# A change to a kernel

A Trainium2 kernel in Tile. Each change is traced through the code before it is run; then its result is given, and at the end why.

## The kernel

This version passes the check below. Parts that the changes do not touch are left out, as marked.

~~~python
import math
from contextlib import ExitStack
import concourse.bass as bass
import concourse.tile as tile
from concourse import mybir
from concourse.masks import make_identity
from concourse._compat import with_exitstack
F32 = mybir.dt.float32
F16 = mybir.dt.float16
BF16 = mybir.dt.bfloat16
I32 = mybir.dt.int32
AF = mybir.ActivationFunctionType
ALU = mybir.AluOpType
AX = mybir.AxisListType
PSUM = bass.MemoryType.PSUM
P = 128
PACK = 8
BITS = 4
MAXQ = 15
EPS = 1e-5
CB = 512
@with_exitstack
def general_block(
    ctx: ExitStack, tc, x, wqkv, bqkv, wo, bo, g_qw, g_sc, g_qz, g_idx, u_qw, u_sc, u_qz, u_idx,
    d_qw, d_sc, d_qz, d_idx, out, xt, ident,
):
    nc = tc.nc
    B, S, H = x.shape
    D = wo.shape[0]
    INTER = g_qw.shape[1]
    NTOK = B * S
    TB = 512
    NB = NTOK // TB
    TPB = TB // P
    KC = H // P
    FC = (INTER + P - 1) // P
    NCB = (INTER + CB - 1) // CB
    FPB = CB // P
    QT = S // P
    BPS = S // TB
    ISD = 1.0 / math.sqrt(D)
    def fw(fc):
        return min(P, INTER - fc * P)
    of = out.flatten_outer_dims()
    const = ctx.enter_context(tc.tile_pool(name="g_const", bufs=1))
    xnp = ctx.enter_context(tc.tile_pool(name="g_xnp", bufs=2))
    small = ctx.enter_context(tc.tile_pool(name="g_small", bufs=4))
    ps_mm = ctx.enter_context(tc.tile_pool(name="g_ps_mm", bufs=2, space=PSUM))
    ps_acc = ctx.enter_context(tc.tile_pool(name="g_ps_acc", bufs=2, space=PSUM))
    ps_tr = ctx.enter_context(tc.tile_pool(name="g_ps_tr", bufs=2, space=PSUM))
    wg = {}
    wu = {}
    for n in range(NCB):
        w = min(CB, INTER - n * CB)
        for kc in range(KC):
            wg[kc, n] = const.tile([P, w], F32, tag=f"wg{kc}_{n}", name=f"wg{kc}_{n}")
            wu[kc, n] = const.tile([P, w], F32, tag=f"wu{kc}_{n}", name=f"wu{kc}_{n}")
    wd = [const.tile([P, H], F32, tag=f"wd{fc}", name=f"wd{fc}") for fc in range(FC)]
    hG = [
        const.tile([P, min(4, FC - 4 * g), TB], F32, tag=f"hG{g}", name=f"hG{g}") for g in range((FC + 3) // 4)
    ]
    hT = [hG[fc // 4][:, fc % 4, :] for fc in range(FC)]
    wqkv_sb = const.tile([P, KC, 3 * D], F32, tag="wqkv", name="wqkv_sb")
    wo_sb = const.tile([P, H], F32, tag="wo", name="wo_sb")
    bo_sb = const.tile([P, H], F32, tag="bo", name="bo_sb")
    bqk_sb = const.tile([P, 2], F32, tag="bqk", name="bqk_sb")
    bv_sb = const.tile([P, D], F32, tag="bv", name="bv_sb")
    def norm_t(blk):
        mv = small.tile([P, TPB, 2], F32, tag="mv", name=f"mv_{blk}")
        for i in range(TPB):
            st = small.tile([P, 6], F32, tag="st", name=f"st_{blk}_{i}")
            nc.vector.bn_stats(st, xt[blk * TPB + i])
            nc.vector.bn_aggr(mv[:, i, :], st)
        ve = small.tile([P, TPB], F32, tag="ve", name=f"ve_{blk}")
        nc.vector.tensor_scalar(ve, mv[:, :, 1], EPS, None, ALU.add)
        sd = small.tile([P, TPB], F32, tag="sd", name=f"sd_{blk}")
        nc.scalar.activation(sd, ve, AF.Sqrt)
        r0 = small.tile([P, TPB], F32, tag="r0", name=f"r0_{blk}")
        nc.vector.reciprocal(r0, sd)
        t = small.tile([P, TPB], F32, tag="t", name=f"t_{blk}")
        nc.vector.tensor_mul(t, r0, r0)
        nc.vector.tensor_mul(t, t, ve)
        nc.vector.tensor_scalar(t, t, -0.5, 1.5, ALU.mult, ALU.add)
        r = small.tile([P, TPB], F32, tag="r", name=f"r_{blk}")
        nc.vector.tensor_mul(r, r0, t)
        xnT = xnp.tile([P, KC, TB], F32, tag="xnT", name=f"xnT_{blk}")
        for i in range(TPB):
            xn = xnp.tile([P, H], F32, tag="xn", name=f"xn_{blk}_{i}")
            nc.vector.tensor_scalar(
                xn, xt[blk * TPB + i], mv[:, i, 0:1], r[:, i : i + 1], ALU.subtract, ALU.mult
            )
            pt = ps_tr.tile([P, KC, P], F32, tag="tr", name=f"pt_{blk}_{i}")
            for kc in range(KC):
                nc.tensor.transpose(pt[:, kc, :], xn[:, kc * P : (kc + 1) * P], ident)
            nc.vector.tensor_copy(xnT[:, :, i * P : (i + 1) * P], pt)
        return xnT
    def gate_up(blk, xnT, dq=None):
        for fc in range(FC):
            w = fw(fc)
            n, c = fc // FPB, (fc % FPB) * P
            gu = ps_mm.tile([P, 2 * TB], F32, tag="mm", name=f"gu_{blk}_{fc}")
# ... lines 102 to 112 left out
            sg = xnp.tile([P, TB], F32, tag="sg", name=f"sg_{blk}_{fc}")
            nc.scalar.activation(sg[:w], gu[:w, 0:TB], AF.Silu)
            nc.vector.tensor_mul(hT[fc][:w], sg[:w], gu[:w, TB : 2 * TB])
    def down(blk, store):
        for i in range(TPB):
            t = blk * TPB + i
            po = ps_acc.tile([P, H], F32, tag="acc", name=f"po_{blk}_{i}")
# ... lines 120 to 131 left out
    GW = {"g": (0, g_sc, g_qz, g_idx), "u": (32, u_sc, u_qz, u_idx), "d": (64, d_sc, d_qz, d_idx)}
    NG = {k: v[1].shape[0] for k, v in GW.items()}
    NP = 64 + NG["d"]
    with tc.tile_pool(name="g_dqc", bufs=1) as dqc, tc.tile_pool(name="g_dqp", bufs=2) as dqp:
        s_all = dqc.tile([NP, INTER], F32, tag="s_all", name="s_all")
        z_all = dqc.tile([NP, INTER], BF16, tag="z_all", name="z_all")
        oh = dqc.tile([NP, INTER], F32, tag="oh", name="oh")
        ohb = dqc.tile([NP, INTER], BF16, tag="ohb", name="ohb")
        sh = dqc.tile([P, 1], I32, tag="sh", name="sh")
        with tc.tile_pool(name="g_prep", bufs=1) as prep:
            qz = prep.tile([NP, INTER // PACK], I32, tag="qz", name="qz")
            idx = prep.tile([NP, INTER], I32, tag="idx", name="idx")
            neg = prep.tile([NP, INTER], F32, tag="neg", name="neg")
            gno = prep.tile([NP, 1], I32, tag="gno", name="gno")
            gnf = prep.tile([NP, 1], F32, tag="gnf", name="gnf")
            ng = prep.tile([NP, 1], F32, tag="ng", name="ng")
            ng1 = prep.tile([NP, 1], F32, tag="ng1", name="ng1")
# ... lines 149 to 154 left out
            for p0, sc, zz, ix in GW.values():
                G, K = sc.shape[0], ix.shape[0]
# ... lines 157 to 176 left out
        def dequant(which, kc, c0, dest):
# ... lines 178 to 183 left out
            raw = dqp.tile([P, CB], I32, tag="raw", name=f"raw_{nm}", bufs=2)
# ... lines 185 to 190 left out
            q = dqp.tile([P, CB], I32, tag="q", name=f"q_{nm}", bufs=1)
# ... lines 192 to 194 left out
            ps = ps_tr.tile([P, CB], F32, tag="tr", name=f"ps_{nm}")
            pz = ps_acc.tile([P, CB], F32, tag="acc", name=f"pz_{nm}")
# ... lines 197 to 203 left out
            qd = dqp.tile([P, CB], F32, tag="qd", name=f"qd_{nm}", bufs=1)
            nc.vector.tensor_tensor(qd[:rows, :w], q[:rows, :w], pz[:rows, :w], ALU.subtract)
            nc.vector.tensor_tensor(dest[:rows], qd[:rows, :w], ps[:rows, :w], ALU.mult)
        def col_block(n):
            return [
                lambda which=which, kc=kc, wt=wt: dequant(which, kc, n * CB, wt[kc, n])
                for which, wt in (("g", wg), ("u", wu))
                for kc in range(KC)
            ]
# ... lines 213 to 221 left out
        for fc in range(FC):
            slots.setdefault(2 * fc + 1, []).append(lambda fc=fc: dequant("d", fc, 0, wd[fc]))
        def dq_slot(fc, half):
            for work in slots.get(2 * fc + half, []):
                work()
# ... lines 227 to 242 left out
    with tc.tile_pool(name="g_att", bufs=1) as att, tc.tile_pool(name="g_attp", bufs=2) as attp:
        for b in range(B):
            b0 = b * BPS
            qT, kT, v = [], [], []
            for j in range(BPS):
                xa = att_x[b0 + j]
                for nm, col, dst in (("q", 0, qT), ("k", 1, kT)):
                    pq = ps_acc.tile([P, TB], F32, tag="acc", name=f"p{nm}_{b}_{j}")
# ... lines 251 to 258 left out
                    tt = att.tile([P, TB], F32, tag=f"{nm}{j}", name=f"{nm}T_{b}_{j}")
                    nc.vector.tensor_scalar(tt, pq, bqk_sb[:, col : col + 1], None, ALU.add)
                    dst.append(tt)
                pv = ps_acc.tile([P, TPB, D], F32, tag="acc", name=f"pv_{b}_{j}")
# ... lines 263 to 271 left out
                vt = att.tile([P, TPB, D], F32, tag=f"v{j}", name=f"v_{b}_{j}")
# ... lines 273 to 275 left out
            def scores(i):
                sc = ps_mm.tile([P, S], F32, tag="mm", name=f"sc_{b}_{i}")
# ... lines 278 to 282 left out
                mx = small.tile([P, 1], F32, tag="mx", name=f"mx_{b}_{i}")
                nc.vector.tensor_reduce(mx, sc, AX.X, ALU.max)
                nmx = small.tile([P, 1], F32, tag="nmx", name=f"nmx_{b}_{i}")
                nc.vector.tensor_scalar(nmx, mx, -ISD, None, ALU.mult)
                pr = attp.tile([P, S], F32, tag="pr", name=f"pr_{b}_{i}")
                sm = small.tile([P, 1], F32, tag="sm", name=f"sm_{b}_{i}")
                nc.scalar.activation(pr, sc, AF.Exp, bias=nmx, scale=ISD, accum_out=sm)
                rs = small.tile([P, 1], F32, tag="rs", name=f"rs_{b}_{i}", bufs=QT)
# ... lines 291 to 294 left out
            def probs_t(i, pr):
                c = (i % TPB) * P
                for g in range(QT // 4):
                    pt = ps_tr.tile([P, 4, P], F32, tag="tr", name=f"ppt_{b}_{i}_{g}")
                    for kk in range(4):
                        kt = 4 * g + kk
                        nc.tensor.transpose(pt[:, kk, :], pr[:, kt * P : (kt + 1) * P], ident)
                    if g % 2:
                        nc.scalar.copy(hG[g][:, :, c : c + P], pt)
                    else:
                        nc.vector.tensor_copy(hG[g][:, :, c : c + P], pt)
            def attend(j, rss):
                po = ps_acc.tile([P, TB], F32, tag="acc", name=f"pav_{b}_{j}")
# ... lines 308 to 315 left out
                oT = attp.tile([P, TB], F32, tag="oT", name=f"oT_{b}_{j}")
                nc.vector.tensor_copy(oT, po)
                for i in range(TPB):
                    t = b * QT + j * TPB + i
                    pw = ps_acc.tile([P, H], F32, tag="acc", name=f"pw_{b}_{j}_{i}")
# ... lines 321 to 341 left out
SMIN, SMAX = 2.0**-14, 2.0**-6
XS = 2.0**10
HS = 2.0
QS = 2.0**4
WS = 2.0**10
OS = 2.0**-24
LNP = 14 * math.log(2.0)
class Fast:
    def __init__(self, tc, ins, out):
        self.tc, self.nc = tc, tc.nc
        (self.x, self.wqkv, self.bqkv, self.wo, self.bo, self.g_qw, self.g_sc, self.g_qz, self.g_idx,
         self.u_qw, self.u_sc, self.u_qz, self.u_idx, self.d_qw, self.d_sc, self.d_qz, self.d_idx) = ins
        self.out = out
        self.B, self.S, self.H = self.x.shape
        self.D = self.wo.shape[0]
        self.INTER = self.g_qw.shape[1]
        self.NTOK = self.B * self.S
        self.KC = self.H // P
        self.FC = (self.INTER + P - 1) // P
        self.GD = self.d_sc.shape[0]
        self.NU = self.NTOK // 512
        self.blocks = [(0, 128), (128, 128), (256, 256), (512, 512), (1024, self.INTER - 1024)]
    def hold(self, ins, anchor):
        if anchor is not None:
            self.tc.add_manual_dep(
                ins.ins, anchor.ins.name,
                mybir.DependencyInfo(mybir.DependencyClass.NoSync, mybir.DependencyReason.DATA),
                reason="order of issue",
            )
        return ins
    def fw(self, fc):
        return min(P, self.INTER - fc * P)
    def load_x(self, p, anchor=None):
        xf = self.x.flatten_outer_dims()
        ins = self.nc.sync.dma_start(
            self.xp[p], xf[2 * p * P : 2 * (p + 1) * P, :].rearrange("(t p) c -> p t c", p=P)
        )
        self.hold(ins, anchor)
    def before(self, const, ctx):
        nc, tc = self.nc, self.tc
        KC, FC, H, INTER, GD = self.KC, self.FC, self.H, self.INTER, self.GD
        FCP = FC * P
        xf = self.x.flatten_outer_dims()
        pre = ctx.enter_context(tc.tile_pool(name="pre", bufs=1))
        pps = ctx.enter_context(tc.tile_pool(name="pre_ps", bufs=1, space=PSUM))
        self.xp = [const.tile([P, 2, H], F32, tag=f"x{i}", name=f"x{i}") for i in range(self.NTOK // P // 2)]
        self.xt = [self.xp[i // 2][:, i % 2, :] for i in range(self.NTOK // P)]
        for i in range(4):
            eng = nc.sync if i % 2 == 0 else nc.scalar
            eng.dma_start(self.xt[i], xf[i * P : (i + 1) * P, :])
        flat = lambda s: s.rearrange("g c -> (g c)").rearrange("(p j) -> p j", p=P)
        ga = pre.tile([P, 2, KC], I32, name="ga")
        gd = pre.tile([32, INTER // 32], I32, name="gd")
        nc.gpsimd.dma_start(ga[:, 0, :], self.g_idx.rearrange("(p j) -> p j", p=P))
        nc.gpsimd.dma_start(ga[:, 1, :], self.u_idx.rearrange("(p j) -> p j", p=P))
        nc.gpsimd.dma_start(gd, self.d_idx.rearrange("(p j) -> p j", p=32))
        sc = pre.tile([P, 2, KC * INTER // P], F32, name="sc")
        nc.sync.dma_start(sc[:, 0, :], flat(self.g_sc))
        nc.sync.dma_start(sc[:, 1, :], flat(self.u_sc))
        nr = (GD - 1) * H // P
        self.sd = const.tile([P, 2, nr], F32, tag="sd", name="sd")
        for j in range(2):
            nc.sync.dma_start(self.sd[:, j, :], flat(self.d_sc[j : GD - 1 + j, :]))
        NP = 64 + GD
        self.gw = {"g": (0, KC), "u": (32, KC), "d": (64, GD)}
        self.raw0 = self.xp[7].bitcast(I32)
        self.s_all = [self.xp[5].rearrange("p t c -> p (t c)"), self.xp[6].rearrange("p t c -> p (t c)")]
        cut = self.s_all[0].shape[1]
        nc.vector.memset(self.s_all[1][:, INTER - cut : FCP - cut], SMAX)
        for kc in range(KC):
            self.load_raw([("g", kc, 0), ("u", kc, 0)], P, self.raw0[:, :, kc * P : (kc + 1) * P])
            if kc == 1:
                for k, s in (("g", self.g_sc), ("u", self.u_sc)):
                    p0, G = self.gw[k]
                    nc.sync.dma_start(self.s_all[0][p0 : p0 + G, :], s[:, :cut])
                    nc.sync.dma_start(self.s_all[1][p0 : p0 + G, : INTER - cut], s[:, cut:])
        self.ident = const.tile([P, P], F32, tag="ident", name="ident")
        make_identity(nc, self.ident)
        self.sh = const.tile([P, 1], I32, tag="sh", name="sh")
        nc.gpsimd.iota(self.sh, pattern=[[0, 1]], base=0, channel_multiplier=1)
        nc.vector.tensor_scalar(self.sh, self.sh, PACK - 1, 2, ALU.bitwise_and, ALU.logical_shift_left)
        self.qz = const.tile([NP, INTER // PACK], I32, tag="qz", name="qz")
        nc.vector.memset(self.qz, 0)
        for k, z in (("g", self.g_qz), ("u", self.u_qz), ("d", self.d_qz)):
            p0, G = self.gw[k]
            nc.gpsimd.dma_start(self.qz[p0 : p0 + G, : z.shape[1]], z)
        pl = pre.tile([P, 1], F32, name="pl")
        nc.vector.memset(pl, 0.0)
        nc.scalar.activation(pl, pl, AF.Silu)
        ea = pre.tile([P, 2, KC], I32, name="ea")
        ed = pre.tile([32, INTER // 32], I32, name="ed")
        nc.gpsimd.iota(ea, pattern=[[0, 2], [1, KC]], base=0, channel_multiplier=KC)
        nc.gpsimd.iota(ed, pattern=[[1, INTER // 32]], base=0, channel_multiplier=INTER // 32)
        nc.vector.tensor_scalar(ea, ea, 7, None, ALU.logical_shift_right)
        nc.vector.tensor_scalar(ed, ed, 7, None, ALU.logical_shift_right)
        bad = pre.tile([P, 6], F32, name="bad")
        nea = pre.tile([P, 2, KC], F32, name="nea")
        ned = pre.tile([32, INTER // 32], F32, name="ned")
        nc.vector.memset(bad, 0.0)
        nc.vector.tensor_tensor(nea, ga, ea, ALU.not_equal)
        nc.vector.tensor_tensor(ned, gd, ed, ALU.not_equal)
        nc.vector.tensor_reduce(bad[:, 0:1], nea, AX.XY, ALU.max)
        nc.vector.tensor_reduce(bad[:32, 1:2], ned, AX.X, ALU.max)
        lim = pre.tile([P, 4], F32, name="lim")
        for j, sv in enumerate((sc.rearrange("p j r -> p (j r)"), self.sd.rearrange("p j r -> p (j r)"))):
            sq = pre.tile([P, sv.shape[1]], F32, name=f"sq{j}")
            nc.vector.tensor_tensor(sq, sv, sv, ALU.mult)
            nc.vector.tensor_reduce(lim[:, j : j + 1], sq, AX.X, ALU.min)
            nc.vector.tensor_reduce(lim[:, 2 + j : 3 + j], sq, AX.X, ALU.max)
        nc.vector.tensor_scalar(bad[:, 2:4], lim[:, 0:2], SMIN * SMIN, None, ALU.is_lt)
        nc.vector.tensor_scalar(bad[:, 4:6], lim[:, 2:4], SMAX * SMAX, None, ALU.is_gt)
        b1 = pre.tile([P, 1], F32, name="b1")
        nc.vector.tensor_reduce(b1, bad, AX.X, ALU.max)
        ones = pre.tile([P, 1], F32, name="ones")
        nc.gpsimd.memset(ones, 1.0)
        pf = pps.tile([1, 1], F32, name="pf")
        nc.tensor.matmul(pf, b1, ones, start=True, stop=True)
        self.flag = const.tile([1, 1], I32, tag="flag", name="flag")
        nc.vector.tensor_copy(self.flag, pf)
        self.small = const
        self.mv0, self.y0 = self.norm_stats(0, "f0")
    def start(self, pool):
        nc = self.nc
        KC, FC, H, INTER, GD = self.KC, self.FC, self.H, self.INTER, self.GD
        mv, y = self.mv0, self.y0
        z, sel = self.zeros(pool)
        nb = pool.tile([P, 4], F32, name="nb")
        nc.vector.scalar_tensor_tensor(nb, mv[:, :, 0], -1.0, y, ALU.mult, ALU.mult)
        tr = [self.ps.tile([P, 512], F32, tag="gu", name=f"tr{kc}", bufs=4) for kc in range(KC)]
        for i in range(4):
            xn = self.ln.tile([P, H], F32, tag="xn", name=f"xn0_{i}")
            if i % 2:
                nc.vector.tensor_scalar(
                    xn, self.xt[i], mv[:, i, 0:1], y[:, i : i + 1], ALU.subtract, ALU.mult
                )
            else:
                nc.scalar.activation(
                    xn, self.xt[i], AF.Identity, bias=nb[:, i : i + 1], scale=y[:, i : i + 1]
                )
            for kc in range(KC):
                nc.tensor.transpose(
                    tr[kc][:, i * P : (i + 1) * P], xn[:, kc * P : (kc + 1) * P], self.ident
                )
        for kc in range(KC):
            nc.scalar.copy(self.xT0[:, kc, :], tr[kc])
            nc.vector.tensor_tensor(self.xT0[:, KC + kc, :], tr[kc], self.xT0[:, kc, :], ALU.subtract)
        pz = self.ps.tile([P, 2, 512], F32, tag="d", name="pz")
        for kc in range(KC):
            c = slice(kc * P, (kc + 1) * P)
            for j, p0 in enumerate((0, 32)):
                nc.tensor.matmul(
                    pz[:, j, c], sel[p0 : p0 + KC, kc, :], z[p0 : p0 + KC, 0:P],
                    start=(kc == 0), stop=True, skip_group_check=True,
                )
            q = pool.tile([P, 2, P], I32, tag="q", name=f"q0_{kc}", bufs=2)
            nc.vector.tensor_scalar(
                q, self.raw0[:, :, c], self.sh, MAXQ, ALU.logical_shift_right, ALU.bitwise_and
            )
            nc.vector.tensor_tensor(self.iw[kc, 0], q, pz[:, :, c], ALU.subtract)
        pst = self.ps.tile([P, 2, 512], F32, tag="d", name="pst")
        sT = pool.tile([P, 2, FC, KC], F32, name="sT")
        for h, p0 in ((0, 0), (1, 32)):
            for fc in range(FC):
                s, c = self.s_all[fc // 8], fc % 8 * P
                nc.tensor.transpose(
                    pst[:, h, fc * KC : (fc + 1) * KC], s[p0 : p0 + KC, c : c + P],
                    self.ident[p0 : p0 + KC, p0 : p0 + KC],
                )
            nc.vector.tensor_copy(
                sT[:, h], pst[:, h, 0 : FC * KC].rearrange("p (f k) -> p f k", k=KC)
            )
        nc.vector.reciprocal(self.rho, sT[:, :, :, 1:KC])
        nc.vector.tensor_tensor(self.rho, self.rho, sT[:, :, :, 0 : KC - 1], ALU.mult)
        nc.vector.tensor_scalar(self.sF[:, 0, :], sT[:, 0, :, KC - 1], 1.0 / XS, None, ALU.mult)
        nc.vector.tensor_scalar(self.sF[:, 1, :], sT[:, 1, :, KC - 1], HS / XS, None, ALU.mult)
        nr = (GD - 1) * H // P
        rr = pool.tile([P, nr], F32, name="rr")
        nc.vector.reciprocal(rr, self.sd[:, 1, :])
        nc.vector.tensor_tensor(rr, rr, self.sd[:, 0, :], ALU.mult)
        nc.sync.dma_start(self.rd_d, rr)
    def norm_stats(self, u, tag):
        nc = self.nc
        mv = self.small.tile([P, 4, 2], F32, tag="mv", name=f"mv_{tag}")
        for i in range(4):
            st = self.small.tile([P, 6], F32, tag="st", name=f"st_{tag}_{i}", bufs=2)
            nc.vector.bn_stats(st, self.xt[4 * u + i])
            nc.vector.bn_aggr(mv[:, i, :], st)
        ve = self.small.tile([P, 4], F32, tag="ve", name=f"ve_{tag}")
        nc.vector.tensor_scalar(ve, mv[:, :, 1], EPS, None, ALU.add)
        y = self.small.tile([P, 4], F32, tag="y", name=f"y_{tag}")
        yi = self.small.tile([P, 4], I32, tag="yi", name=f"yi_{tag}")
        t = self.small.tile([P, 4], F32, tag="t", name=f"t_{tag}")
        nc.vector.tensor_scalar(yi, ve.bitcast(I32), 1, None, ALU.logical_shift_right)
        nc.vector.tensor_scalar(y.bitcast(I32), yi, -1.0, float(0x5F3759DF), ALU.mult, ALU.add)
        nc.vector.tensor_scalar(ve, ve, -0.5, None, ALU.mult)
        for n in range(3):
            nc.vector.tensor_tensor(t, y, y, ALU.mult)
            nc.vector.tensor_tensor(t, t, ve, ALU.mult)
            nc.vector.scalar_tensor_tensor(y, t, 1.5, y, ALU.add, ALU.mult)
        nc.vector.tensor_scalar(y, y, XS, None, ALU.mult)
        return mv, y
    def norm_t(self, u, tag, xT):
        nc = self.nc
        mv, y = self.norm_stats(u, tag)
        for i in range(4):
            xn = self.ln.tile([P, self.H], F32, tag="xn", name=f"xn_{tag}_{i}")
            nc.vector.tensor_scalar(
                xn, self.xt[4 * u + i], mv[:, i, 0:1], y[:, i : i + 1], ALU.subtract, ALU.mult
            )
            hl = self.ln.tile([P, 2, self.H], F16, tag="hl", name=f"hl_{tag}_{i}")
            nc.scalar.copy(hl[:, 0, :], xn)
            nc.gpsimd.tensor_tensor(hl[:, 1, :], xn, hl[:, 0, :], ALU.subtract)
            nc.sync.dma_start(
                xT[:, :, i * P : (i + 1) * P], hl.rearrange("p a c -> p (a c)"), transpose=True
            )
    def zeros(self, pool):
        nc = self.nc
        KC, INTER, GD = self.KC, self.INTER, self.GD
        NP, W = 64 + GD, INTER // PACK
        z = pool.tile([NP, INTER], F16, name="z")
        zw = z.rearrange("g (c j) -> g j c", j=PACK)
        h = W // 2
        for c0 in (0, h):
            zi = self.f4.tile([NP, PACK, h], I32, tag="f4", name=f"zi_{c0}")
            for j in range(PACK):
                nc.vector.tensor_scalar(
                    zi[:, j, :], self.qz[:, c0 : c0 + h], BITS * j, MAXQ,
                    ALU.logical_shift_right, ALU.bitwise_and,
                )
            nc.scalar.activation(zw[:, :, c0 : c0 + h], zi, AF.Copy, bias=1.0)
        sel = pool.tile([32 + KC, KC, P], F16, name="sel")
        for k in ("g", "u"):
            p0, G = self.gw[k]
            nc.scalar.copy(
                sel[p0 : p0 + G],
                self.ident[p0 : p0 + G, p0 : p0 + G].unsqueeze(2).to_broadcast([G, G, P]),
            )
            nc.sync.dma_start(self.z_gu["gu".index(k)], z[p0 : p0 + G, :])
        p0, G = self.gw["d"]
        nc.sync.dma_start(self.z_d, z[p0 : p0 + G, : self.H])
        return z, sel
    def load_raw(self, parts, w, raw):
        nc = self.nc
        for j, (k, kc, c0) in enumerate(parts):
            qw = {"g": self.g_qw, "u": self.u_qw, "d": self.d_qw}[k]
            ncol = qw.shape[1]
            rows = min(P, qw.shape[0] * PACK - kc * P)
            nc.sync.dma_start(
                raw[:rows, j, :w],
                bass.AP(
                    tensor=qw.tensor,
                    offset=qw.offset + kc * (P // PACK) * ncol + c0,
                    ap=[[ncol, rows // PACK], [0, PACK], [1, w]],
                ),
            )
    def unpack(self, parts, w, dest, pool):
# ... lines 598 to 600 left out
        k, kc, c0 = parts[0]
        rows = min(P, {"d": self.INTER}.get(k, self.H) - kc * P)
        raw = pool.tile([P, 2, CB], I32, tag="raw", name=f"raw_{nm}", bufs=3)
        z = pool.tile([P, 2, CB], F16, tag="zb", name=f"zb_{nm}", bufs=3)
# ... lines 605 to 611 left out
        q = pool.tile([P, 2, CB], I32, tag="q", name=f"q_{nm}", bufs=2)
        q16 = pool.tile([P, 2, CB], F16, tag="q16", name=f"q16_{nm}", bufs=2)
        nc.vector.tensor_scalar(
            q[:rows, :n, :w], raw[:rows, :n, :w], self.sh[:rows], MAXQ,
            ALU.logical_shift_right, ALU.bitwise_and,
        )
        nc.scalar.copy(q16[:rows, :n, :w], q[:rows, :n, :w])
        return nc.vector.tensor_tensor(
            dest[:rows], q16[:rows, :n, :w], z[:rows, :n, :w], ALU.subtract
        )
    def after(self, ctx):
        nc, tc = self.nc, self.tc
        KC, FC, H, INTER, GD, D = self.KC, self.FC, self.H, self.INTER, self.GD, self.D
        base = ctx.enter_context(tc.tile_pool(name="base", bufs=1))
        self.small = ctx.enter_context(tc.tile_pool(name="small", bufs=2))
        self.ln = ctx.enter_context(tc.tile_pool(name="ln", bufs=2))
        self.ff = ctx.enter_context(tc.tile_pool(name="ff", bufs=3))
        self.f4 = ctx.enter_context(tc.tile_pool(name="f4", bufs=2))
        self.xTp = ctx.enter_context(tc.tile_pool(name="xTp", bufs=2))
        self.qkp = ctx.enter_context(tc.tile_pool(name="qkp", bufs=3))
        self.ps = ctx.enter_context(tc.tile_pool(name="ps", bufs=2, space=PSUM))
        NU = self.NU
        self.wq = base.tile([P, 2, KC, 3 * D], F16, tag="wq", name="wq")
        self.woh = base.tile([P, 2, H], F16, tag="woh", name="woh")
        self.bo_sb = base.tile([P, H], F32, tag="bo", name="bo_sb")
        self.bqk = base.tile([P, 2], F32, tag="bqk", name="bqk")
        self.bv = base.tile([P, D], F32, tag="bv", name="bv")
        self.scl = base.tile([P, 1], F32, tag="scl", name="scl")
        self.gam = base.tile([P, 1], F32, tag="gam", name="gam")
        self.sd9 = base.tile([P, H], F32, tag="sd9", name="sd9")
        iwd2 = [
            base.tile([P, min(2, FC - f), H], F16, tag=f"iwd{f}", name=f"iwd{f}")
# ... lines 644 to 647 left out
        self.iw = {}
        for n, (c0, w) in reversed(list(enumerate(self.blocks))):
            for kc in range(KC):
                self.iw[kc, n] = base.tile([P, 2, w], F16, tag=f"iw{kc}_{n}", name=f"iw{kc}_{n}")
        self.rho = base.tile([P, 2, FC, KC - 1], F32, tag="rho", name="rho")
        self.sF = base.tile([P, 2, FC], F32, tag="sF", name="sF")
        self.xT0 = base.tile([P, 2 * KC, 512], F16, tag="xT0", name="xT0")
        self.z_gu = self.dram.tile([2, KC, INTER], F16, name="z_gu")
        self.z_d = self.dram.tile([GD, H], F16, name="z_d")
        self.rd_d = self.dram.tile([P, (GD - 1) * H // P], F32, name="rd_d")
        self.rd = base.tile([P, GD - 1, H], F32, tag="rd", name="rd")
        xT = {("f", 0): self.xT0}
        def norm(k, u, t=None):
            t = t if t is not None else self.xTp.tile([P, 2 * KC, 512], F16, tag="xT", name=f"xT_{k}{u}")
            self.norm_t(u, f"{k}{u}", t)
            xT[k, u] = t
        rd_row = self.rd_d.rearrange("p j -> (p j)")
        def load_rd(g):
            nc.sync.dma_start(
                self.rd[:, g : g + 3, :].rearrange("p g c -> p (g c)"),
                rd_row[g * H : (g + 3) * H].partition_broadcast(P),
            )
        with tc.tile_pool(name="dq", bufs=1, side="right") as dq:
            self.start(dq)
            def dq_block(n):
                c0, w = self.blocks[n]
                for kc in range(KC):
                    self.last = self.unpack([("g", kc, c0), ("u", kc, c0)], w, self.iw[kc, n], dq)
            def dq_down(f):
                self.unpack([("d", fc, 0) for fc in range(f, min(f + 2, FC))], H, self.iwd2[f // 2], dq)
            def hook0(fc):
# ... lines 679 to 683 left out
                if fc == 1:
                    self.load_x(2, self.last)
                    self.load_x(3, self.last)
                    self.hold(
                        nc.sync.dma_start(self.sd9, self.d_sc[GD - 1, :].partition_broadcast(P)), self.last
                    )
                    nc.vector.tensor_scalar(self.sd9, self.sd9, 0.5 / HS, None, ALU.mult)
                if fc % 2 == 0 and fc + 2 < FC:
                    dq_down(fc + 2)
                if fc in (1, 4):
                    load_rd(fc + 2)
                if fc in (0, 1, 4):
                    dq_block({0: 2, 1: 3, 4: 4}[fc])
            self.ffn(0, xT["f", 0], "a", hook0)
            norm("f", 1)
        with tc.tile_pool(name="wp", bufs=1, side="right") as wp:
            self.load_x(4, self.last)
            self.load_x(5, self.last)
            self.load_x(6, self.last)
            self.load_x(7, self.last)
            wts = self.weights(wp)
            self.ffn(1, xT["f", 1], "a", lambda fc: next(wts) if fc in (1, 5, 7) else None)
            norm("f", 2)
        with tc.tile_pool(name="att", bufs=2, side="right") as self.att:
            self.ffn(2, xT["f", 2], "a")
            norm("f", 3)
            self.ffn(3, xT["f", 3], "a")
            norm("a", 0)
            self.qkv(0, xT["a", 0])
            norm("a", 1, self.xT0)
            self.qkv(1, xT["a", 1])
            norm("a", 2)
            S, A = self.scores, self.attend
# ... lines 717 to 741 left out
    def ffn(self, u, xT, ph, hook=None):
        nc = self.nc
        KC, FC, H, GD = self.KC, self.FC, self.H, self.GD
        pd = []
        for p in range(2):
            pd.append(self.ps.tile([P, 2, H], F32, tag="d", name=f"pd_{ph}{u}_{p}"))
        for fc in range(FC):
# ... lines 749 to 752 left out
            gu = [self.ps.tile([P, 512], F32, tag="gu", name=f"gu{h}_{nm}", bufs=4) for h in range(2)]
# ... lines 754 to 770 left out
            sg = self.ff.tile([P, 512], F32, tag="sg", name=f"sg_{nm}")
# ... lines 772 to 775 left out
            hh = self.ff.tile([P, 2, 512], F16, tag="hh", name=f"hh_{nm}")
# ... lines 777 to 797 left out
        of = self.out.flatten_outer_dims()
        for p in range(2):
            y = self.f4.tile([P, 2, H], F32, tag="f4", name=f"y_{ph}{u}_{p}")
# ... lines 801 to 807 left out
    def weights(self, wp):
        nc, tc = self.nc, self.tc
        KC, H, D = self.KC, self.H, self.D
# ... lines 811 to 813 left out
        w32 = wp.tile([P, KC, 3 * D], F32, name="w32")
        wo32 = wp.tile([P, H], F32, name="wo32")
        self.hold(nc.sync.dma_start(w32, self.wqkv.rearrange("(kc p) f -> p kc f", p=P)), self.last)
        self.hold(nc.sync.dma_start(wo32, self.wo), self.last)
        b3 = wp.tile([P, 3], F32, name="b3")
        self.hold(nc.sync.dma_start(b3, self.bqkv.rearrange("(t p) -> p t", p=P)), self.last)
        wf = w32.rearrange("p k f -> p (k f)")
        mm = wp.tile([P, 6], F32, name="mm")
# ... lines 822 to 828 left out
        mn = wp.tile([P, 6], F32, name="mn")
        nc.vector.tensor_scalar(mn, mm, -1.0, None, ALU.mult)
        nc.vector.tensor_tensor(mm, mm, mn, ALU.max)
        m2 = wp.tile([P, 2], F32, name="m2")
# ... lines 833 to 835 left out
        pm = self.ps.tile([P, 512], F32, tag="gu", name="pm", bufs=4)
        nc.tensor.transpose(pm[:2, 0:P], m2, self.ident)
        m1 = wp.tile([2, 1], F32, name="m1")
        nc.vector.tensor_reduce(m1, pm[:2, 0:P], AX.X, ALU.max)
        nc.vector.tensor_scalar(m1, m1, 2.0**-40, 2.0**40, ALU.max, ALU.min)
        pw = wp.tile([2, 2], F32, name="pw")
# ... lines 842 to 847 left out
        dg = wp.tile([2, 2, 2], F32, name="dg")
        for j in range(2):
            nc.vector.tensor_scalar(dg[:, j, :], self.ident[:2, :2], pw[:, j : j + 1], None, ALU.mult)
        on2 = wp.tile([2, P], F32, name="on2")
        nc.vector.memset(on2, 1.0)
        yield
        pn = self.ps.tile([P, 512], F32, tag="gu", name="pn", bufs=4)
        nc.tensor.matmul(pn[:, 0:4], on2, dg.rearrange("p a b -> p (a b)"), start=True, stop=True)
        ms = wp.tile([P, 4], F32, name="ms")
        nc.vector.tensor_copy(ms, pn[:, 0:4])
        inv = wp.tile([P, 2], F32, name="inv")
# ... lines 859 to 875 left out
    PARTS = ((0, 0), (0, 1), (1, 0))
    def qkv(self, u, xa):
        nc = self.nc
        KC, D = self.KC, self.D
        sq = QS / (XS * WS)
        qk = self.qkp.tile([P, 2, 2, 512], F16, tag="qk", name=f"qk_{u}")
        vv = self.qkp.tile([P, 2, 4, D], F16, tag="vv", name=f"vv_{u}", bufs=4)
# ... lines 883 to 885 left out
        for c in range(2):
            pq = self.ps.tile([P, 512], F32, tag="gu", name=f"pq_{u}_{c}", bufs=4)
# ... lines 888 to 896 left out
            t = self.ff.tile([P, 512], F32, tag="sg", name=f"tq_{u}_{c}")
# ... lines 898 to 900 left out
        pv = self.ps.tile([P, 4, D], F32, tag="gu", name=f"pv_{u}", bufs=4)
# ... lines 902 to 911 left out
        t = self.ff.tile([P, 4, D], F32, tag="sg", name=f"tv_{u}")
# ... lines 913 to 920 left out
    def scores(self, b, p):
        nc = self.nc
        S, QT = self.S, self.S // P
        pT = self.att.tile([P, 2 * QT, 2 * P], F16, tag="pT", name=f"pT_{b}_{p}", bufs=3)
# ... lines 925 to 927 left out
        for t in range(2):
            i = 2 * p + t
            qu = self.qk[2 * b + i // 4]
            sc = self.ps.tile([P, 2, 512], F32, tag="d", name=f"sc_{b}_{i}")
# ... lines 932 to 942 left out
            mx = self.small.tile([P, 1], F32, tag="mx", name=f"mx_{b}_{i}")
            nc.vector.tensor_reduce(mx, scf, AX.X, ALU.max)
            nmx = self.small.tile([P, 1], F32, tag="nmx", name=f"nmx_{b}_{i}")
            nc.vector.tensor_scalar(nmx, mx, self.scl, -1.0, ALU.mult, ALU.mult)
            nc.vector.tensor_scalar(nmx, nmx, LNP, None, ALU.add)
            pr = self.f4.tile([P, S], F32, tag="f4", name=f"pr_{b}_{i}")
            sm = self.small.tile([P, 1], F32, tag="sm", name=f"sm_{b}_{i}")
            nc.scalar.activation(pr, scf, AF.Exp, bias=nmx, scale=self.scl, accum_out=sm)
            rs = self.small.tile([P, 1], F32, tag="rs", name=f"rs_{b}_{i}", bufs=QT)
# ... lines 952 to 954 left out
            ph = self.att.tile([P, 2, S], F16, tag="ph", name=f"ph_{b}_{i}", bufs=2)
# ... lines 956 to 958 left out
    def attend(self, b, p):
        nc = self.nc
        QT = self.S // P
        pT = self.pT[b, p]
        po = self.ps.tile([P, 2 * P], F32, tag="gu", name=f"po_{b}_{p}", bufs=4)
# ... lines 964 to 972 left out
        oh = self.ff.tile([P, 2, 2 * P], F16, bufs=2, tag="oh", name=f"oh_{b}_{p}")
        nc.scalar.activation(oh[:, 0, :], po, AF.Copy, scale=OS)
        nc.vector.scalar_tensor_tensor(oh[:, 1, :], po, OS, oh[:, 0, :], ALU.mult, ALU.subtract)
        for t in range(2):
            i = 2 * p + t
            pw = self.ps.tile([P, self.H], F32, tag="gu", name=f"pw_{b}_{i}", bufs=4)
# ... lines 979 to 988 left out
def macaron_block(tc, *args):
    nc = tc.nc
    ins, out = args[:-1], args[-1]
    with tc.tile_pool(name="const", bufs=1) as const, tc.tile_pool(
        name="dram", bufs=1, space=bass.MemoryType.DRAM
    ) as dram:
        fast = Fast(tc, ins, out)
        fast.dram = dram
        with ExitStack() as ctx:
            fast.before(const, ctx)
        bad = nc.values_load(fast.flag, min_val=0, max_val=P)
        with tc.If(bad == 0) as cmp:
            with ExitStack() as ctx:
                fast.after(ctx)
        with cmp.Else():
            for p in range(2, len(fast.xp)):
                fast.load_x(p)
            general_block(tc, *args, fast.xt, fast.ident)
_INS = [
# ... lines 1008 to 1012 left out
_OUTS = [((2, 1024, 512), "float32")]
def kernel(**inputs):
    import numpy as _np
    import concourse.bacc as _bacc
    import concourse.tile as _tile
# ... lines 1018 to 1020 left out
    arrays, args = {}, []
    for name in _INS:
        a = _np.ascontiguousarray(inputs[name])
        arrays[f"in_{name}_dram"] = a
        args.append(nc.dram_tensor(f"in_{name}_dram", a.shape, _mybir.dt.from_np(a.dtype), kind="ExternalInput").ap())
    for i, (shape, dtype) in enumerate(_OUTS):
        dt = _mybir.dt.from_np(_np.dtype(dtype))
        args.append(nc.dram_tensor(f"out_{i}_dram", shape, dt, kind="ExternalOutput").ap())
# ... lines 1029 to 1034 left out
~~~

## The check

Each version is built for the chip and then run in the instruction-level simulator with its race detector on. The run must end, and the outputs must be finite and agree with the reference within bounds. A version can fail by a data race, a semaphore race, a deadlock, NaN or inf, wrong values, a read of memory that it has not written, or a refusal by the build. The simulator fills memory that was never written with NaN and refuses most reads of bytes that still belong to an earlier tile. Tile gives a tile its slot at its first write; tiles of one tag take their slots in the order in which the code first writes them, while other ready work may be reordered; a deadlock over slots is found when the kernel is built. The race detector takes semaphore waits and drains, with what follows from them, as order. Queue order serves between TensorE's matmuls and transposes, except in the row-tile case below; on another engine it does not order a compute instruction's write after an earlier compute instruction's read, whatever the distance. It also counts as data races, when nothing orders them, two engines on one PSUM bank and 32-partition quadrant, reads included; two matmuls from different row tiles of one tiling mode into one bank and quadrant; and two Pool instructions in which different Q7 cores both read or both write the same 16 partitions, the cores being counted from each operand's start partition. A wait on an engine's compute instruction covers its earlier compute instructions. Most reads of SBUF or PSUM bytes last written under another tensor's name are refused, padding included.

## Change 1, to the kernel above

~~~diff
--- before.py
+++ after.py
@@ -360,7 +360,7 @@
         self.FC = (self.INTER + P - 1) // P
         self.GD = self.d_sc.shape[0]
         self.NU = self.NTOK // 512
-        self.blocks = [(0, 128), (128, 128), (256, 256), (512, 512), (1024, self.INTER - 1024)]
+        self.blocks = [(0, 256), (256, 256), (512, 512), (1024, self.INTER - 1024)]
     def hold(self, ins, anchor):
         if anchor is not None:
             self.tc.add_manual_dep(
@@ -377,44 +377,34 @@
             self.xp[p], xf[2 * p * P : 2 * (p + 1) * P, :].rearrange("(t p) c -> p t c", p=P)
         )
         self.hold(ins, anchor)
-    def before(self, const, ctx):
+    def before(self, const):
         nc, tc = self.nc, self.tc
         KC, FC, H, INTER, GD = self.KC, self.FC, self.H, self.INTER, self.GD
         FCP = FC * P
         xf = self.x.flatten_outer_dims()
-        pre = ctx.enter_context(tc.tile_pool(name="pre", bufs=1))
-        pps = ctx.enter_context(tc.tile_pool(name="pre_ps", bufs=1, space=PSUM))
         self.xp = [const.tile([P, 2, H], F32, tag=f"x{i}", name=f"x{i}") for i in range(self.NTOK // P // 2)]
         self.xt = [self.xp[i // 2][:, i % 2, :] for i in range(self.NTOK // P)]
         for i in range(4):
             eng = nc.sync if i % 2 == 0 else nc.scalar
             eng.dma_start(self.xt[i], xf[i * P : (i + 1) * P, :])
-        flat = lambda s: s.rearrange("g c -> (g c)").rearrange("(p j) -> p j", p=P)
-        ga = pre.tile([P, 2, KC], I32, name="ga")
-        gd = pre.tile([32, INTER // 32], I32, name="gd")
-        nc.gpsimd.dma_start(ga[:, 0, :], self.g_idx.rearrange("(p j) -> p j", p=P))
-        nc.gpsimd.dma_start(ga[:, 1, :], self.u_idx.rearrange("(p j) -> p j", p=P))
-        nc.gpsimd.dma_start(gd, self.d_idx.rearrange("(p j) -> p j", p=32))
-        sc = pre.tile([P, 2, KC * INTER // P], F32, name="sc")
-        nc.sync.dma_start(sc[:, 0, :], flat(self.g_sc))
-        nc.sync.dma_start(sc[:, 1, :], flat(self.u_sc))
+        NP = 64 + GD
+        self.gw = {"g": (0, KC), "u": (32, KC), "d": (64, GD)}
+        W0 = self.blocks[0][1]
+        self.raw0 = [self.xp[6 + kc // 2].bitcast(I32)[:, :, kc % 2 * W0 : (kc % 2 + 1) * W0] for kc in range(KC)]
+        self.s_all = [self.xp[4].rearrange("p t c -> p (t c)"), self.xp[5].rearrange("p t c -> p (t c)")]
+        cut = self.s_all[0].shape[1]
+        nc.vector.memset(self.s_all[1][:, INTER - cut : FCP - cut], SMAX)
         nr = (GD - 1) * H // P
         self.sd = const.tile([P, 2, nr], F32, tag="sd", name="sd")
-        for j in range(2):
-            nc.sync.dma_start(self.sd[:, j, :], flat(self.d_sc[j : GD - 1 + j, :]))
-        NP = 64 + GD
-        self.gw = {"g": (0, KC), "u": (32, KC), "d": (64, GD)}
-        self.raw0 = self.xp[7].bitcast(I32)
-        self.s_all = [self.xp[5].rearrange("p t c -> p (t c)"), self.xp[6].rearrange("p t c -> p (t c)")]
-        cut = self.s_all[0].shape[1]
-        nc.vector.memset(self.s_all[1][:, INTER - cut : FCP - cut], SMAX)
         for kc in range(KC):
-            self.load_raw([("g", kc, 0), ("u", kc, 0)], P, self.raw0[:, :, kc * P : (kc + 1) * P])
+            self.load_raw([("g", kc, 0), ("u", kc, 0)], W0, self.raw0[kc])
             if kc == 1:
                 for k, s in (("g", self.g_sc), ("u", self.u_sc)):
                     p0, G = self.gw[k]
                     nc.sync.dma_start(self.s_all[0][p0 : p0 + G, :], s[:, :cut])
                     nc.sync.dma_start(self.s_all[1][p0 : p0 + G, : INTER - cut], s[:, cut:])
+        for j in range(2):
+            nc.sync.dma_start(self.sd[:, j, :], self.flat(self.d_sc[j : GD - 1 + j, :]))
         self.ident = const.tile([P, P], F32, tag="ident", name="ident")
         make_identity(nc, self.ident)
         self.sh = const.tile([P, 1], I32, tag="sh", name="sh")
@@ -425,9 +415,23 @@
         for k, z in (("g", self.g_qz), ("u", self.u_qz), ("d", self.d_qz)):
             p0, G = self.gw[k]
             nc.gpsimd.dma_start(self.qz[p0 : p0 + G, : z.shape[1]], z)
-        pl = pre.tile([P, 1], F32, name="pl")
+        pl = const.tile([P, 1], F32, tag="pl", name="pl")
         nc.vector.memset(pl, 0.0)
         nc.scalar.activation(pl, pl, AF.Silu)
+        self.mv0, self.y0 = self.norm_stats(0, "f0")
+    def flat(self, s):
+        return s.rearrange("g c -> (g c)").rearrange("(p j) -> p j", p=P)
+    def check(self, pre):
+        nc = self.nc
+        KC, INTER = self.KC, self.INTER
+        ga = pre.tile([P, 2, KC], I32, name="ga")
+        gd = pre.tile([32, INTER // 32], I32, name="gd")
+        nc.gpsimd.dma_start(ga[:, 0, :], self.g_idx.rearrange("(p j) -> p j", p=P))
+        nc.gpsimd.dma_start(ga[:, 1, :], self.u_idx.rearrange("(p j) -> p j", p=P))
+        nc.gpsimd.dma_start(gd, self.d_idx.rearrange("(p j) -> p j", p=32))
+        sc = pre.tile([P, 2, KC * INTER // P], F32, name="sc")
+        nc.sync.dma_start(sc[:, 0, :], self.flat(self.g_sc))
+        nc.sync.dma_start(sc[:, 1, :], self.flat(self.u_sc))
         ea = pre.tile([P, 2, KC], I32, name="ea")
         ed = pre.tile([32, INTER // 32], I32, name="ed")
         nc.gpsimd.iota(ea, pattern=[[0, 2], [1, KC]], base=0, channel_multiplier=KC)
@@ -454,20 +458,17 @@
         nc.vector.tensor_reduce(b1, bad, AX.X, ALU.max)
         ones = pre.tile([P, 1], F32, name="ones")
         nc.gpsimd.memset(ones, 1.0)
-        pf = pps.tile([1, 1], F32, name="pf")
-        nc.tensor.matmul(pf, b1, ones, start=True, stop=True)
-        self.flag = const.tile([1, 1], I32, tag="flag", name="flag")
-        nc.vector.tensor_copy(self.flag, pf)
-        self.small = const
-        self.mv0, self.y0 = self.norm_stats(0, "f0")
+        pf = self.ps.tile([P, 512], F32, tag="gu", name="pf", bufs=4)
+        nc.tensor.matmul(pf[:1, :1], b1, ones, start=True, stop=True)
+        nc.vector.tensor_copy(self.flag, pf[:1, :1])
     def start(self, pool):
         nc = self.nc
         KC, FC, H, INTER, GD = self.KC, self.FC, self.H, self.INTER, self.GD
         mv, y = self.mv0, self.y0
         z, sel = self.zeros(pool)
+        y0 = self.last_y
         nb = pool.tile([P, 4], F32, name="nb")
         nc.vector.scalar_tensor_tensor(nb, mv[:, :, 0], -1.0, y, ALU.mult, ALU.mult)
-        tr = [self.ps.tile([P, 512], F32, tag="gu", name=f"tr{kc}", bufs=4) for kc in range(KC)]
         for i in range(4):
             xn = self.ln.tile([P, H], F32, tag="xn", name=f"xn0_{i}")
             if i % 2:
@@ -478,37 +479,43 @@
                 nc.scalar.activation(
                     xn, self.xt[i], AF.Identity, bias=nb[:, i : i + 1], scale=y[:, i : i + 1]
                 )
+            tr = self.ps.tile([P, KC, P], F32, tag="gu", name=f"tr{i}", bufs=4)
             for kc in range(KC):
-                nc.tensor.transpose(
-                    tr[kc][:, i * P : (i + 1) * P], xn[:, kc * P : (kc + 1) * P], self.ident
+                nc.tensor.transpose(tr[:, kc, :], xn[:, kc * P : (kc + 1) * P], self.ident)
+            hi = self.xT0[:, 0:KC, i * P : (i + 1) * P]
+            nc.scalar.copy(hi, tr)
+            nc.vector.tensor_tensor(self.xT0[:, KC:, i * P : (i + 1) * P], tr, hi, ALU.subtract)
+        W0 = self.blocks[0][1]
+        for p in range(KC // 2):
+            pz = self.ps.tile([P, 2, 2, W0], F32, tag="d", name=f"pz{p}")
+            for kc in (2 * p, 2 * p + 1):
+                for j, p0 in enumerate((0, 32)):
+                    nc.tensor.matmul(
+                        pz[:, kc % 2, j, :], sel[p0 : p0 + KC, kc, :], z[p0 : p0 + KC, 0:W0],
+                        start=True, stop=True, skip_group_check=True,
+                    )
+                q = pool.tile([P, 2, W0], I32, tag="q", name=f"q0_{kc}", bufs=2)
+                self.hold(
+                    nc.vector.tensor_scalar(
+                        q, self.raw0[kc], self.sh, MAXQ, ALU.logical_shift_right, ALU.bitwise_and
+                    ),
+                    y0,
                 )
-        for kc in range(KC):
-            nc.scalar.copy(self.xT0[:, kc, :], tr[kc])
-            nc.vector.tensor_tensor(self.xT0[:, KC + kc, :], tr[kc], self.xT0[:, kc, :], ALU.subtract)
-        pz = self.ps.tile([P, 2, 512], F32, tag="d", name="pz")
-        for kc in range(KC):
-            c = slice(kc * P, (kc + 1) * P)
-            for j, p0 in enumerate((0, 32)):
-                nc.tensor.matmul(
-                    pz[:, j, c], sel[p0 : p0 + KC, kc, :], z[p0 : p0 + KC, 0:P],
-                    start=(kc == 0), stop=True, skip_group_check=True,
-                )
-            q = pool.tile([P, 2, P], I32, tag="q", name=f"q0_{kc}", bufs=2)
-            nc.vector.tensor_scalar(
-                q, self.raw0[:, :, c], self.sh, MAXQ, ALU.logical_shift_right, ALU.bitwise_and
-            )
-            nc.vector.tensor_tensor(self.iw[kc, 0], q, pz[:, :, c], ALU.subtract)
-        pst = self.ps.tile([P, 2, 512], F32, tag="d", name="pst")
+                for c in (slice(0, P), slice(P, W0)):
+                    nc.vector.tensor_tensor(
+                        self.iw[kc, 0][:, :, c], q[:, :, c], pz[:, kc % 2, :, c], ALU.subtract
+                    )
+        pst = self.ps.tile([P, 512], F32, tag="gu", name="pst", bufs=4)
         sT = pool.tile([P, 2, FC, KC], F32, name="sT")
         for h, p0 in ((0, 0), (1, 32)):
             for fc in range(FC):
                 s, c = self.s_all[fc // 8], fc % 8 * P
                 nc.tensor.transpose(
-                    pst[:, h, fc * KC : (fc + 1) * KC], s[p0 : p0 + KC, c : c + P],
+                    pst[:, (h * FC + fc) * KC : (h * FC + fc + 1) * KC], s[p0 : p0 + KC, c : c + P],
                     self.ident[p0 : p0 + KC, p0 : p0 + KC],
                 )
             nc.vector.tensor_copy(
-                sT[:, h], pst[:, h, 0 : FC * KC].rearrange("p (f k) -> p f k", k=KC)
+                sT[:, h], pst[:, h * FC * KC : (h + 1) * FC * KC].rearrange("p (f k) -> p f k", k=KC)
             )
         nc.vector.reciprocal(self.rho, sT[:, :, :, 1:KC])
         nc.vector.tensor_tensor(self.rho, self.rho, sT[:, :, :, 0 : KC - 1], ALU.mult)
@@ -516,7 +523,7 @@
         nc.vector.tensor_scalar(self.sF[:, 1, :], sT[:, 1, :, KC - 1], HS / XS, None, ALU.mult)
         nr = (GD - 1) * H // P
         rr = pool.tile([P, nr], F32, name="rr")
-        nc.vector.reciprocal(rr, self.sd[:, 1, :])
+        self.hold(nc.vector.reciprocal(rr, self.sd[:, 1, :]), y0)
         nc.vector.tensor_tensor(rr, rr, self.sd[:, 0, :], ALU.mult)
         nc.sync.dma_start(self.rd_d, rr)
     def norm_stats(self, u, tag):
@@ -527,7 +534,7 @@
             nc.vector.bn_stats(st, self.xt[4 * u + i])
             nc.vector.bn_aggr(mv[:, i, :], st)
         ve = self.small.tile([P, 4], F32, tag="ve", name=f"ve_{tag}")
-        nc.vector.tensor_scalar(ve, mv[:, :, 1], EPS, None, ALU.add)
+        nc.vector.tensor_scalar(ve, mv[:, :, 1], EPS, 1.0 / (XS * XS), ALU.add, ALU.mult)
         y = self.small.tile([P, 4], F32, tag="y", name=f"y_{tag}")
         yi = self.small.tile([P, 4], I32, tag="yi", name=f"yi_{tag}")
         t = self.small.tile([P, 4], F32, tag="t", name=f"t_{tag}")
@@ -537,8 +544,7 @@
         for n in range(3):
             nc.vector.tensor_tensor(t, y, y, ALU.mult)
             nc.vector.tensor_tensor(t, t, ve, ALU.mult)
-            nc.vector.scalar_tensor_tensor(y, t, 1.5, y, ALU.add, ALU.mult)
-        nc.vector.tensor_scalar(y, y, XS, None, ALU.mult)
+            self.last_y = nc.vector.scalar_tensor_tensor(y, t, 1.5, y, ALU.add, ALU.mult)
         return mv, y
     def norm_t(self, u, tag, xT):
         nc = self.nc
@@ -619,10 +625,11 @@
         return nc.vector.tensor_tensor(
             dest[:rows], q16[:rows, :n, :w], z[:rows, :n, :w], ALU.subtract
         )
-    def after(self, ctx):
+    def run(self, const, ctx):
         nc, tc = self.nc, self.tc
         KC, FC, H, INTER, GD, D = self.KC, self.FC, self.H, self.INTER, self.GD, self.D
         base = ctx.enter_context(tc.tile_pool(name="base", bufs=1))
+        self.flag = const.tile([1, 1], I32, tag="flag", name="flag")
         self.small = ctx.enter_context(tc.tile_pool(name="small", bufs=2))
         self.ln = ctx.enter_context(tc.tile_pool(name="ln", bufs=2))
         self.ff = ctx.enter_context(tc.tile_pool(name="ff", bufs=3))
@@ -631,6 +638,7 @@
         self.qkp = ctx.enter_context(tc.tile_pool(name="qkp", bufs=3))
         self.ps = ctx.enter_context(tc.tile_pool(name="ps", bufs=2, space=PSUM))
         NU = self.NU
+        self.before(base)
         self.wq = base.tile([P, 2, KC, 3 * D], F16, tag="wq", name="wq")
         self.woh = base.tile([P, 2, H], F16, tag="woh", name="woh")
         self.bo_sb = base.tile([P, H], F32, tag="bo", name="bo_sb")
@@ -692,8 +700,8 @@
                     dq_down(fc + 2)
                 if fc in (1, 4):
                     load_rd(fc + 2)
-                if fc in (0, 1, 4):
-                    dq_block({0: 2, 1: 3, 4: 4}[fc])
+                if fc in (1, 4):
+                    dq_block({1: 2, 4: 3}[fc])
             self.ffn(0, xT["f", 0], "a", hook0)
             norm("f", 1)
         with tc.tile_pool(name="wp", bufs=1, side="right") as wp:
@@ -702,7 +710,12 @@
             self.load_x(6, self.last)
             self.load_x(7, self.last)
             wts = self.weights(wp)
-            self.ffn(1, xT["f", 1], "a", lambda fc: next(wts) if fc in (1, 5, 7) else None)
+            def hook1(fc):
+                if fc in (1, 5, 7):
+                    next(wts)
+                if fc == 9:
+                    self.check(wp)
+            self.ffn(1, xT["f", 1], "a", hook1)
             norm("f", 2)
         with tc.tile_pool(name="att", bufs=2, side="right") as self.att:
             self.ffn(2, xT["f", 2], "a")
@@ -995,15 +1008,16 @@
         fast = Fast(tc, ins, out)
         fast.dram = dram
         with ExitStack() as ctx:
-            fast.before(const, ctx)
+            fast.run(const, ctx)
         bad = nc.values_load(fast.flag, min_val=0, max_val=P)
-        with tc.If(bad == 0) as cmp:
-            with ExitStack() as ctx:
-                fast.after(ctx)
-        with cmp.Else():
-            for p in range(2, len(fast.xp)):
-                fast.load_x(p)
-            general_block(tc, *args, fast.xt, fast.ident)
+        with tc.If(bad > 0), tc.tile_pool(name="gen", bufs=1) as gen:
+            xf = ins[0].flatten_outer_dims()
+            xt = [gen.tile([P, fast.H], F32, tag=f"x{i}", name=f"gx{i}") for i in range(fast.NTOK // P)]
+            for i, t in enumerate(xt):
+                nc.sync.dma_start(t, xf[i * P : (i + 1) * P, :])
+            ident = gen.tile([P, P], F32, tag="ident", name="gident")
+            make_identity(nc, ident)
+            general_block(tc, *args, xt, ident)
 _INS = [
     "L0_attn_x", "L0_attn_Wqkv", "L0_attn_bqkv", "L0_attn_Wo", "L0_attn_bo",
     "L0_ffn_gate_qweight", "L0_ffn_gate_scales", "L0_ffn_gate_qzeros", "L0_ffn_gate_g_idx",
~~~

### Trace

1. Hunks in order.
- `blocks`: five blocks become four; block 0 is 256 wide.
- `before(const)`: pools `pre` and `pre_ps` go; `raw0[kc]` are views of `xp[6]`, `xp[7]`; `s_all` moves to `xp[4]`, `xp[5]`; `sd` loads move; `pl` gets tag `pl`.
- `norm_stats(0, "f0")` ends `before`; `flat` and `check(pre)` are new methods.
- `pf` becomes a `gu` tile; `flag` is written in `check`.
- `start`: `tr` per token tile, [P, KC, P], tag `gu`; `pz{p}` is [P, 2, 2, W0], tag `d`; `pst` becomes one [P, 512] `gu` tile; holds on `y0`.
- `norm_stats`: XS folded into `ve`; `last_y` recorded.
- `run`: `flag` in `const`; `self.before(base)` after the pools open.
- `hook0`: `dq_block` map {1: 2, 4: 3}; `hook1` calls `check(wp)` at fc 9.
- `macaron_block`: the fast path is unconditional; `If(bad > 0)` holds pool `gen`.

2. Shapes. The output is (2, 1024, 512), so H = 512, KC = 4, NTOK = 2048, eight `xp` tiles, W0 = 256, `cut` = 1024. INTER is not printed. The memset over `INTER - cut : FCP - cut` inside a 1024-wide view gives FCP ≤ 2048, so FC ≤ 16.

3. Names before first use. `norm_stats` needs `self.small`; `run` sets it before `self.before(base)`. `last_y` is set in `before`, then read in `start`. `self.ps` exists when `check` runs. `dest` shapes: `iw[kc, 0]` is [P, 2, 256] and takes two 128-column slices. All of these resolve at build.

4. `raw0`. kc 0: `xp[6]` columns 0:256; kc 1: `xp[6]` 256:512; kc 2 and 3: the same halves of `xp[7]`. `load_raw(..., W0, self.raw0[kc])` writes `raw[:rows, j, :w]` with rows 128, j 0 and 1, w 256, so every byte read by the shift is written under that tile. `s_all` rows 0:4 and 32:36 are loaded up to INTER and the memset covers the padding to FCP. `load_x(4..7)` come later on the same tiles, so Tile orders them behind those reads.

5. `tr`. [P, 4, 128] fp32 is 2048 bytes per partition, one bank. Four full-height transposes fill it, then `nc.scalar.copy(hi, tr)` reads on ScalarE and `tensor_tensor(..., tr, hi, ...)` reads on VectorE. Two engines on one bank? The VectorE instruction reads `hi`, which the copy writes, so it waits for the copy. One PSUM input only. Each tile is released by readers that need no further `gu` slot.

6. `pz` layout. [P, 2, 2, 256] fp32 is 1024 elements, 4096 bytes, two banks. Offset of `pz[:, kc % 2, j, :]` is (kc % 2)·512 + j·256 elements:
- p 0, kc 0, j 0: bytes 0–1023, bank 0; j 1: bytes 1024–2047, bank 0.
- kc 1, j 0: bytes 2048–3071, bank 1; j 1: bytes 3072–4095, bank 1.
- p 1, kc 2 and kc 3: the same pattern in the second `d` slot.
The earlier layout `pz[:, j, c]` of [P, 2, 512] placed j 0 in bank 0 and j 1 in bank 1. Now the bank follows kc, and both j share it.

7. Row tiles of those matmuls. Operands are `sel[p0 : p0 + KC, kc, :]` and `z[p0 : p0 + KC, 0:W0]`, with p0 = 0 for j 0 and p0 = 32 for j 1. The Trainium skill, page "TensorE: Matmul & The Clock Gate", states that the row position comes from the operands' start partition and that matmuls in distinct row groups run concurrently. Both have K = 4, M = 128, so the tiling mode is the same, and both outputs cover all four quadrants.

8. Does anything order j 1 after j 0? The inner loop `for j, p0 in enumerate((0, 32))` traces the two back to back. They write disjoint columns, no other engine touches `pz` between them, and no `hold` is applied. Inputs: both wait on `sel` copies and on `z`, which precede them; the `sel` copies depend on `ident`, not on any matmul into `pz`. Tile gives two TensorE instructions on one bank queue order only, and the check refuses queue order across row tiles of one tiling mode. The Trainium skill, page "PSUM — Partial Sum Buffer", states that different row tiles may not access one bank at the same time and that this was measured to raise the collision error at 4 or more fp32 columns; here there are 256. The pair at kc 0 is a data race on bank 0 of `pz0`, and it repeats for kc 1, 2, 3.

9. Values in `pz`, order aside. Each matmul has `start=True`; the second clears bits over the bank but leaves data, and nothing accumulates, so the flags alone give correct contents.

10. `pst`. Columns (h·FC + fc)·4 reach at most 128, one bank. h 0 uses row tile 0, h 1 row tile 32. Same hazard? The VectorE copy into `sT[:, 0]` is traced between them: it waits for the h 0 transposes, and the h 1 transposes on that bank are serialised behind it. That chain of waits closes it, and it lies after step 8 in any case.

11. `norm_stats`. `ve` = (var + EPS)/2^20, so its inverse root is 2^10·rsqrt(var + EPS) = XS·rsqrt, matching the removed multiply. The smallest value is about 1e-11, a normal fp32; an even power of two leaves the seed's relative error unchanged. `mv` and `y` for "f0" sit in `small` with two slots and are consumed in `start`, before `norm("f", 1)`.

12. Holds. `y0` is the last VectorE Newton step and depends only on `xt[0..3]`; the held shifts and reciprocal feed nothing upstream of it, so no cycle forms.

13. Blocks. The map dequantises block 2 at fc 1 and block 3 at fc 4. Block 1 (fc 2, 3) must come from lines 679–683, which are left out, as is the lookup of blocks in `ffn`; no finding rests on them. Any fault there would lie in code traced after `start`, though a refusal by the build would still come first.

14. `check` and the branch. `pf[:1, :1]` is written by the matmul and read by VectorE; `b1` and `ones` are written in full; `sd` lives in `base`, still open. The `gu` slot is freed by the copy. Whether fc 9 occurs depends on FC, not printed. `gen` holds 16 × 2 KiB, formerly in `const`, which now holds only `flag`, so the general path does not grow. On the fast path `wp` gains the check's tiles; the total cannot be formed without INTER, so a refusal for space stays possible but unshown.

15. Ranking. The row-tile conflict of steps 6–8 is present on every schedule and is met in `start`, ahead of `ffn`, `check` and the branch. Space refusal, or a block mismatch in unseen lines, is only possible. The forecast is a data race on the `pz` bank between the j 0 and j 1 matmuls.

Verdict before the run: it fails with a data race (chance of passing: 5 in 100).

### Result

The version failed with a data race.

~~~text
PsumBankConflict: PSUM bank conflict (core 0): PE WRITE(pz0_264) and the earlier PE WRITE(pz0_264) both use PSUM bank 4, partitions 0-31, and nothing orders them: the earlier instruction is PE instruction #2 and engine PE is only synchronized with PE instructions through #0. PSUM collision: two Tensor Engine matmuls from different row tiles (stationary operands at SBUF partitions 0 and 32, tiling mode 32x128) write the same PSUM bank quadrant (partitions 0-127 and 0-127) without ordering. The PE array runs different row tiles of one tiling mode concurrently; on trn2 this is NRT error 1004 (PSUM_COLLISION) at 4 or more fp32 columns per matmul and silently wrong sums at 1-2 columns.
Prior Instruction I-265 :  PE Matmult wait:S[Activation_49]>=4 out=[dt.float32@pz0_264_set:[[1024, 128], [1, 256]]] in=[dt.float16@z_199_set:[[1376, 4], [1, 256]], dt.float16@sel_220_set:[[512, 4], [1, 128]]] start_tensor_calc=True stop_tensor_calc=True tile_size=(32, 128) tile_position=(0, 0) ldweights=False 
Current Instruction I-266 :  PE Matmult out=[dt.float32@pz0_264_set+256:[[1024, 128], [1, 256]]] in=[dt.float16@z_199_set+44032:[[1376, 4], [1, 256]], dt.float16@sel_220_set+16384:[[512, 4], [1, 128]]] start_tensor_calc=True stop_tensor_calc=True tile_size=(32, 128) tile_position=(32, 0) ldweights=False  update:S[PE_49]+=2
~~~

## Trying a fix

Steps 6–8 found this fault: I-265 is j 0 of kc 0, tile_position (0, 0); I-266 is j 1 at offset 256, tile_position (32, 0), both in bank 4 of `pz0_264`. A repair must give each j its own bank; swapping two indices does so without added waits.

~~~diff
--- before.py
+++ after.py
@@ -492,5 +492,5 @@
                 for j, p0 in enumerate((0, 32)):
                     nc.tensor.matmul(
-                        pz[:, kc % 2, j, :], sel[p0 : p0 + KC, kc, :], z[p0 : p0 + KC, 0:W0],
+                        pz[:, j, kc % 2, :], sel[p0 : p0 + KC, kc, :], z[p0 : p0 + KC, 0:W0],
                         start=True, stop=True, skip_group_check=True,
                     )
@@ -504,5 +504,5 @@
                 for c in (slice(0, P), slice(P, W0)):
                     nc.vector.tensor_tensor(
-                        self.iw[kc, 0][:, :, c], q[:, :, c], pz[:, kc % 2, :, c], ALU.subtract
+                        self.iw[kc, 0][:, :, c], q[:, :, c], pz[:, :, kc % 2, c], ALU.subtract
                     )
         pst = self.ps.tile([P, 512], F32, tag="gu", name="pst", bufs=4)
~~~

Row tile 0 now writes only the first bank of each `pz` tile and row tile 32 only the second. The odd kc shares banks with the even one, but its matmuls wait for the VectorE reads of that bank, and `start=True` clears bits, not data. No tile grows. `pst` still holds both row tiles in one bank and relies on the copy between them; `check` and the branch have not yet been reached. A pass is likely. Chance of passing: 83 in 100.

The patched version passed the check.

The pass confirms that one bank per j removes the race; the patched version was not run on a chip. It cures the fault. "without added waits" is false: an odd kc's matmuls now wait for the VectorE reads of the even kc in the same banks, and that overlap is given up. "must give each j its own bank" is too strong, since a wait between the two matmuls would also do.

## Why change 1 failed

The check states the deciding rule: queue order does not serve between matmuls from different row tiles of one tiling mode into one bank and quadrant. The Trainium skill, page "PSUM — Partial Sum Buffer", has such writes raise error 1004 at 4 or more columns. These write 256, so a chip would be harmed too (not run on a chip). Before the change, `pz[:, j, c]` of [P, 2, 512] kept one bank per j.

The trace in hindsight. Steps 6 to 8 decided it, by the right cause, and they hold; the trace's "bank 0" counts within the tile and is the message's bank 4.

Steps 13 and 14 left doubts open on left-out lines and the unprinted INTER. The patched version differs from the failing one only in the `pz` lines and passes, which settles the block mapping and the space doubt. The message's stride 1376 for `z` gives FC = 11, so fc 9 occurs and `pst` uses 88 columns. The shared `pst` bank of step 10 also stands in the patched version, consistent with the VectorE copy ordering the two row tiles.

To carry over. When a change moves the outputs of matmuls whose operands lie in different row tiles, compute each output's bank and quadrants. Check that no two row tiles of one tiling mode write the same bank and quadrant, or that a wait separates those writes.
